# A change to a kernel

A Trainium2 kernel in raw Bass. Each change is traced through the code before it is run; then its result is given, and at the end why.

## The inputs

The reference program's inputs, by name, type and shape:

~~~text
x: float32 [10000, 1024]
src: int32 [5000]
dst: int32 [5000]
L0_gnn_rms_w: float32 [1024]
L0_gnn_W_down: float32 [1024, 256]
L0_gnn_Wl: float32 [256, 256]
L0_gnn_Wr: float32 [256, 256]
L0_gnn_att: float32 [4, 64]
L0_gnn_W_up: float32 [256, 1024]
L0_ffn_w1: float32 [64, 1024]
L0_ffn_b1: float32 [64]
L0_ffn_w2: float32 [1024, 64]
L0_ffn_b2: float32 [1024]
L1_gnn_W: float32 [1024, 1024]
L1_gnn_b: float32 [1024]
L1_ffn_w_gate: int32 [48, 1024]
L1_ffn_w_up: int32 [48, 1024]
L1_ffn_w_down: int32 [1024, 48]
~~~

## The kernel

This version passes the check below. Parts that the changes do not touch are left out, as marked.

~~~python
from contextlib import ExitStack
import concourse.bass as bass
from concourse import mybir
FP32 = mybir.dt.float32
BF16 = mybir.dt.bfloat16
FP16 = mybir.dt.float16
I32 = mybir.dt.int32
ALU = mybir.AluOpType
ACT = mybir.ActivationFunctionType
AX = mybir.AxisListType
RMAX = bass.bass_isa.ReduceOp.absmax
P = 128
N, D, E = 10000, 1024, 5000
HID, HEADS, FFN1, FFN2 = 256, 4, 64, 48
HD = HID // HEADS
KT = D // P
TPB = 4
BLK = TPB * P
NB = -(-N // BLK)
NP = NB * BLK
NT = NP // P
ET = -(-E // P)
EP = ET * P
UPROW = 64
LN_EPS, RMS_EPS, DEN_EPS = 1e-5, 1e-6, 1e-16
SLOPE, QP, MIN_RANGE = 0.2, 127.0, 1e-6
MAGIC = 1.5 * 2.0 ** 23
SKIP = float(2 ** 20)
FAR = -1.0e30
YSCALE, WMAX = 2.0 ** 10, 2.0 ** 12
LEAD = 16
class Chain:
    def __init__(self, eng, sem, base=0):
        self.eng, self.sem, self.base, self.n = eng, sem, base, 0
    def link(self, ins):
        self.n += 1
        ins.then_inc(self.sem, 1)
        self.eng.wait_ge(self.sem, self.base + self.n)
def rsqrt_rest(nc, ch, var, sd, r, tmp):
    ch.link(nc.vector.reciprocal(r, sd))
# ... lines 41 to 44 left out
def build(nc, x, xT, src_row, dst_row, src_col, dst_col, rms_w, W_down, Wl, Wr, att, W_up,
          w1T, b1, w2T, b2, gcnT, gcn_b, w_gateT, w_upT, w_downT, ident_in, out):
    T = nc.dram_tensor("node_rows", [NP, 2 * HID], FP32).ap()
    X1 = nc.dram_tensor("x1_rows", [NP, D], FP32).ap()
    X3 = nc.dram_tensor("x3_rows", [NP, D], FP32).ap()
    HP = nc.dram_tensor("h_rows", [NP, D], FP32).ap()
    DIS_D = nc.dram_tensor("dis_rows", [NP, 1], FP32).ap()
    by_src = nc.dram_tensor("by_src", [EP, 2], FP32).ap()
    sorted_key = [nc.dram_tensor(f"sorted_{n}", [EP, 1], FP32).ap() for n in ("src", "dst")]
    by_dst = nc.dram_tensor("by_dst", [EP, 2], FP32).ap()
    T_half = T.rearrange("n (h c) -> (n h) c", h=2)
    keep = ExitStack()
    used = []
    def maker(ctx):
        def sb(name, shape, dt=FP32):
            return ctx.enter_context(nc.sbuf_tensor(name, shape, dt))
        def ps(name, shape, dt=FP32):
            return ctx.enter_context(nc.psum_tensor(name, shape, dt))
        def sem(name):
            used.append(ctx.enter_context(nc.semaphore(name)))
            return used[-1]
        return sb, ps, sem
    def clear_used():
        with nc.Block() as block:
            @block.sync
            def _(sp):
                numbers = sorted(s.num for s in used)
                assert numbers == list(range(numbers[0], numbers[-1] + 1))
                sp.sem_clear(range(numbers[0], numbers[-1] + 1))
        used.clear()
    def rows(ap, i, b, width):
        return ap[bass.ds(i * (2 * BLK) + b * BLK, BLK), 0:width].rearrange("(j p) d -> p j d", p=P)
# ... lines 77 to 85 stand in the diff
        e127 = sbk("e127", [P, 1])
        scal = sbk("scal", [P, 16])
        w1q = sbk("w1q", [P, KT, FFN1], BF16)
        w2q = sbk("w2q", [FFN1 + 3, D], BF16)
        b1c = sbk("b1c", [FFN1, 2])
        with ExitStack() as ctx:
            sb, ps, sem = maker(ctx)
            SORT_FIRST, SORT_PER, HOT_PER = 4, 3, 5
            SORT_BLOCKS = (ET - SORT_FIRST) // SORT_PER
            assert SORT_BLOCKS % 2 == 0 and HOT_PER * (NB - SORT_BLOCKS) == ET
            scratch = sb("scratch", [P, EP], I32)
            junk = scratch[:, 0:EP // 2].bitcast(BF16)
            junk_act = scratch[:, EP // 2:EP].bitcast(BF16)
            key = [sb(f"key{k}", [P, EP]) for k in range(2)]
            col_int = [sb(f"col_int{k}", [P, ET], I32) for k in range(2)]
# ... lines 101 to 106 left out
            pos = [sb(f"pos{k}", [P, ET], I32) for k in range(2)]
            tri = sb("tri", [P, P])
            iota = sb("iota", [P, P])
            hi_int = sb("hi_int", [P, ET], I32)
            lo_int = sb("lo_int", [P, ET], I32)
# ... lines 112 to 141 left out
            s_chain = sem("project_chain")
# ... lines 143 to 181 left out
            with nc.Block() as block:
                @block.sync
                def _(sp):
                    for s in leads:
                        sp.sem_inc(s, LEAD)
# ... lines 187 to 192 left out
                    for k, (r, c) in enumerate(((src_row, src_col), (dst_row, dst_col))):
                        if k:
                            sp.wait_ge(s_conv, 1)
                        sp.dma_start(scratch[:, :], r.partition_broadcast(P)).then_inc(loaded[k], 16)
# ... lines 197 to 200 left out
                    def part(i, s, sorts, hots, more):
                        b = i * 2 + s
                        if more:
                            sp.wait_ge(s_xt_free, LEAD + b)
                            sp.dma_start(xt[:, 1 - s], xT[:, bass.ds((b + 1) * BLK, BLK)].rearrange(
                                "(k p) n -> p k n", p=P)).then_inc(s_xt[1 - s], 16)
                        sp.wait_ge(s_xb_free, b + 1)
                        sp.dma_start(xb[:, s], rows(x, i, s, D)).then_inc(s_xb[s], 16)
# ... lines 209 to 213 left out
                    with nc.allow_non_contiguous_dma(reason="one value of every node or edge"):
                        sp.dma_start(DIS_D.rearrange("(t p) o -> p (t o)", p=P), dis[:, :]).then_inc(s_end, 16)
                        sp.wait_ge(s_scat, 16 * 2 * ET)
                        for k, table in enumerate((by_src, by_dst)):
                            sp.dma_start(sorted_key[k], table[:, 0:1]).then_inc(s_end, 16)
# ... lines 219 to 221 left out
                def _(pool):
                    nc.gpsimd.memset(tri[:, :], 1.0).then_inc(s_const, 1)
                    nc.gpsimd.memset(e127[:, :], 0.0).then_inc(s_const, 1)
# ... lines 225 to 279 left out
                def _(act):
                    def sign(t):
                        act.wait_ge(s_shift, LEAD + t)
                        nc.scalar.activation(junk_act, key[1][:, :], ACT.Sign, bias=col[:, bass.ds(t, 1), 1:2].rearrange(
                            "p a b -> p (a b)"), scale=-1.0, accum_out=count[1][:, bass.ds(t, 1)]).then_inc(s_sign, 1)
                    def copy_xd(b, s):
                        for m in range(2):
                            act.wait_ge(s_xd, LEAD + b * 2 + m + 1)
                            act.wait_ge(s_lr, LEAD + b * TPB - TPB)
                            nc.scalar.activation(xdT[:, s, m, :], p_xd[:, s, m, :], ACT.Copy).then_inc(s_xde, 1)
                        act.sem_inc(s_xt_free, 1)
# ... lines 291 to 294 left out
                    def part(i, s, sorts, hots, more):
# ... lines 296 to 313 left out
                        act.dma_start(rows(T, i, s, 2 * HID), lr[:, s]).then_inc(s_lrfree[s], 16)
# ... lines 315 to 320 left out
                def _(dve):
# ... lines 322 to 327 left out
                    dve.sem_inc(s_wf, 1)
                    dve.wait_ge(loaded[0], 32)
                    ch.link(nc.vector.tensor_scalar(key[0][:, :], scratch[:, :], 0.25, None, ALU.add))
                    dve.sem_inc(s_conv, 1)
# ... lines 332 to 335 left out
                    dve.sem_inc(s_wc, 1)
# ... lines 337 to 343 left out
                    dve.sem_inc(s_key, 1)
# ... lines 345 to 348 left out
                    dve.sem_inc(s_xb_free, 2)
# ... lines 350 to 354 left out
                    STEPS = 8
                    base = ch.n
                    def rank(t, ch):
# ... lines 358 to 369 left out
                        dve.sem_inc(s_shift, 1)
# ... lines 371 to 375 left out
                    def finish_ranks(ch):
# ... lines 377 to 381 left out
                        dve.sem_inc(s_pos, 1)
# ... lines 383 to 395 left out
                        dve.sem_inc(s_b2, 1)
                    FINISH = 5 + 7 + 5
                    after = base + SORT_BLOCKS * per_sort + FINISH
                    def part(i, s, sorts, hots, more):
# ... lines 400 to 409 left out
                        dve.sem_inc(s_xb_free, 1)
# ... lines 411 to 417 left out
                        dve.sem_inc(s_var, 1)
# ... lines 419 to 423 left out
                        dve.sem_inc(s_r, 1)
                        for u in range(1, sorts):
                            rank(b * SORT_PER + SORT_FIRST + u, ch)
                        if hots:
                            dve.wait_ge(s_hist, LEAD + (b - SORT_BLOCKS) * HOT_PER)
                            for u in range(hots):
                                c1 = bass.ds((b - SORT_BLOCKS) * HOT_PER + u, 1)
                                nc.vector.tensor_scalar(one_lo[:, u, :], iota[:, :], lo[:, c1], None, ALU.is_equal)
                                nc.vector.tensor_scalar(one_hi[:, u, :], iota[:, 0:NT], hi[:, c1], None,
                                                        ALU.is_equal).then_inc(s_hot, 1)
                        assert ch.n == (per_sort if sorts else STEPS), ch.n
                    with dve.Fori(0, SORT_BLOCKS // 2) as i:
                        for s in range(2):
                            part(i, s, SORT_PER, 0, True)
                    ch = Chain(dve, s_chain, base + SORT_BLOCKS * per_sort)
                    finish_ranks(ch)
                    assert ch.n == FINISH, ch.n
                    with dve.Fori(SORT_BLOCKS // 2, NB // 2) as i:
                        for s in range(2):
                            part(i, s, 0, HOT_PER, True)
                    ch = Chain(dve, s_chain, after + (NB - SORT_BLOCKS) * STEPS)
                    dve.wait_ge(s_hist, LEAD + ET + 1)
                    nc.vector.tensor_scalar(deg[:, 0, :], hist[:, :], 1.0, None, ALU.add).then_inc(s_deg, 1)
                    dve.wait_ge(s_dsd, 1)
# ... lines 448 to 645 stand in the diff
            mean1 = sbn("mean1", [P, NT])
            r1 = sbn("r1", [P, NT])
            far1 = sbn("far1", [P, 2, NT])
            hT = sbn("hT", [FFN1, NP])
            hmax = sbn("hmax", [P, NB])
            whi = sbn("whi", [P, KT, D], FP16)
            wlo = sbn("wlo", [P, KT, D], FP16)
            gscale = sbn("gscale", [P, 2])
            with ExitStack() as ctx:
                mix(nc, maker(ctx), T, x, X1, W_up, gcnT, whi, wlo, gscale, ident, mean1, r1, far1)
            with ExitStack() as ctx:
                quant1(nc, maker(ctx), X1, identb, w1q, b1c, scal, mean1, r1, far1, hT, hmax)
            with ExitStack() as ctx:
                conv(nc, maker(ctx), rows, X1, X3, HP, gcn_b, whi, wlo, gscale, w2q, ident, dis, scal, hT, hmax)
        with ExitStack() as ctx:
# ... lines 661 to 666 stand in the diff
            dve.wait_ge(*x_ready(j))
        for h in range(2):
            last = nc.vector.bn_stats(st[:, j, h, :], xs[:, j, h * 512:(h + 1) * 512])
    ch.link(last)
    nc.vector.memset(small[:, 4, :], 0.0)
    for j in range(TPB):
        last = nc.vector.bn_aggr(mv[:, j, :], st[:, j])
    ch.link(last)
    ch.link(nc.vector.tensor_scalar(small[:, 0, :], mv[:, :, 1], LN_EPS, None, ALU.add))
    dve.sem_inc(s_var, 1)
# ... lines 677 to 679 left out
STAT_STEPS = 9
def run_blocks(eng, part, slots):
    with eng.Fori(0, NB // slots - 1) as i:
# ... lines 683 to 686 left out
def block_rows(ap, b, width):
    return ap[bass.ds(b * BLK, BLK), 0:width].rearrange("(j p) d -> p j d", p=P)
def mix(nc, made, T, x, X1, W_up, gcnT, whi, wlo, gscale, ident, mean1, r1, far1):
    sb, ps, sem = made
# ... lines 691 to 693 left out
    g = sb("g", [P, 2, TPB, HID])
# ... lines 695 to 701 left out
    carry = sb("carry_mix", [P, TPB])
# ... lines 703 to 710 left out
    s_chain = sem("mix_chain")
    s_g = [sem(f"g_loaded{s}") for s in range(2)]
# ... lines 713 to 722 left out
    with nc.Block() as block:
        @block.sync
        def _(sp):
            for s in leads:
                sp.sem_inc(s, LEAD)
            sp.dma_start(g[:, 0], block_rows(T, 0, HID)).then_inc(s_g[0], 16)
            sp.dma_start(wu[:, :, :], W_up.rearrange("(k p) n -> p k n", p=P)).then_inc(s_w, 16)
            def part(b, s, left):
                if left:
                    sp.wait_ge(s_t, LEAD + b * 2)
                    sp.dma_start(g[:, 1 - s], block_rows(T, b + 1, HID)).then_inc(s_g[1 - s], 16)
                sp.wait_ge(s_x_free, b + 1)
                sp.dma_start(xb[:, s], block_rows(x, b, D)).then_inc(s_x[s], 16)
            run_blocks(sp, part, 2)
        @block.gpsimd
        def _(pool):
# ... lines 739 to 742 left out
            for k in range(KT):
# ... lines 744 to 748 left out
                nc.gpsimd.tensor_tensor(wlo[:, k, :], wst[:, k, :], whi[:, k, :], ALU.subtract).then_inc(s_pool, 1)
            pool.wait_ge(s_pool, 3 * KT)
        @block.tensor
        def _(pe):
            def turn(b, s, loads):
                pe.wait_ge(s_g[s], loads)
# ... lines 755 to 776 left out
        def _(act):
            def copy(b, s):
                for m in range(2):
                    act.wait_ge(s_t, LEAD + b * 2 + m + 1)
                    act.wait_ge(s_p, LEAD + b * TPB - TPB)
                    nc.scalar.activation(gT[:, s, m, :], p_t[:, m, :], ACT.Copy).then_inc(s_te, 1)
            copy(0, 0)
            def part(b, s, left):
                if left:
                    copy(b + 1, 1 - s)
                act.wait_ge(s_var, b + 1)
                nc.scalar.activation(small[:, 1, :], small[:, 0, :], ACT.Sqrt).then_inc(s_sd, 1)
                act.wait_ge(s_x1, LEAD + b * TPB + TPB)
                act.dma_start(block_rows(X1, b, D), x1[:, s]).then_inc(s_out[s], 16)
# ... lines 791 to 794 left out
        def _(dve):
            dve.sem_inc(s_x_free, 2)
            STEPS = STAT_STEPS + 3
            OFFSET = 3
            def part(b, s, left):
# ... lines 800 to 811 left out
                dve.sem_inc(s_x_free, 1)
# ... lines 813 to 818 left out
                dve.sem_inc(s_var, 1)
# ... lines 820 to 834 left out
            dve.sem_inc(s_gsc, 1)
            assert ch.n == OFFSET
            run_blocks(dve, part, 2)
def quant1(nc, made, X1, identb, w1q, b1c, scal, mean1, r1, far1, hT, hmax):
    sb, ps, sem = made
    SLOTS = 4
# ... lines 841 to 849 left out
    s_chain = sem("quant_chain")
    s_top = sem("top_ready")
    s_topall = sem("top_all")
    s_x = [sem(f"q_x1_loaded{s}") for s in range(SLOTS)]
# ... lines 854 to 862 left out
    with nc.Block() as block:
        @block.sync
        def _(sp):
            for s in leads:
                sp.sem_inc(s, LEAD)
            for s in range(SLOTS - 1):
                sp.dma_start(xb[:, s], block_rows(X1, s, D)).then_inc(s_x[s], 16)
            def part(b, s, left):
                if left >= SLOTS - 1:
                    n = (s - 1) % SLOTS
                    sp.wait_ge(s_x_free, LEAD + b)
                    sp.dma_start(xb[:, n], block_rows(X1, b + SLOTS - 1, D)).then_inc(s_x[n], 16)
            run_blocks(sp, part, SLOTS)
        @block.gpsimd
        def _(pool):
            pool.wait_ge(s_top, 1)
            nc.gpsimd.partition_all_reduce(top[:, :], top[:, :], P, RMAX).then_inc(s_topall, 1)
# ... lines 880 to 891 left out
            def part(b, s, left):
                if left:
                    for j in range(TPB):
                        turn(b + 1, j)
                pe.wait_ge(s_te, LEAD + b * TPB + TPB)
                pe.wait_ge(s_hg, LEAD + b - 1)
                for k in range(KT):
                    last = nc.tensor.matmul(p_h[0:FFN1, s % 2, :], w1q[:, k, :], yT[:, s % 2, k, :], start=(k == 0),
                                            stop=(k == KT - 1))
                last.then_inc(s_h, 1)
            run_blocks(pe, part, SLOTS)
        @block.scalar
        def _(act):
            def copy(b, u):
                act.wait_ge(s_h, LEAD + b - 1)
                for j in range(TPB):
                    act.wait_ge(s_t, LEAD + b * TPB + j + 1)
                    nc.scalar.activation(yT[:, u, :, j * P:(j + 1) * P],
                                         p_t[:, j % 2, :].rearrange("p (k n) -> p k n", k=KT),
                                         ACT.Copy).then_inc(s_te, 1)
            copy(0, 0)
            def part(b, s, left):
                if left:
                    copy(b + 1, (s + 1) % 2)
                act.wait_ge(s_h, LEAD + b + 1)
                nc.scalar.activation(hT[:, bass.ds(b * BLK, BLK)], p_h[0:FFN1, s % 2, :], ACT.Gelu,
                                     bias=b1c[:, 1:2], scale=scal[0:FFN1, 5:6]).then_inc(s_hg, 1)
            run_blocks(act, part, SLOTS)
        @block.vector
        def _(dve):
# ... lines 922 to 927 left out
            nc.vector.tensor_reduce(top[:, :], a[:, :], AX.X, ALU.max).then_inc(s_top, 1)
# ... lines 929 to 936 left out
            base = ch.n
            def quantise(b, slot, loads):
# ... lines 939 to 949 left out
                dve.sem_inc(s_x_free, 1)
# ... lines 951 to 955 left out
            def part(b, s, left):
                if left:
                    quantise(b + 1, (s + 1) % SLOTS, (b - s) * 4 + (32 if s == SLOTS - 1 else 16))
                largest(b)
# ... lines 960 to 963 left out
def conv(nc, made, rows, X1, X3, HP, gcn_b, whi, wlo, gscale, w2q, ident, dis, scal, hT, hmax):
    sb, ps, sem = made
# ... lines 966 to 984 left out
    s_chain = sem("conv_chain")
# ... lines 986 to 1007 left out
    CHAIN = STAT_STEPS + 1
# ... lines 1009 to 1014 left out
    with nc.Block() as block:
        @block.sync
        def _(sp):
            for s in leads:
                sp.sem_inc(s, LEAD)
            sp.dma_start(brow[:, :], gcn_b.partition_broadcast(P)).then_inc(s_w, 16)
# ... lines 1021 to 1024 left out
            def part(i, s, front, _):
                b = i * 2 + s
                if front:
                    sp.wait_ge(s_x3[1 - s], LEAD + (i + s) * 16 * TPB)
                    sp.dma_start(xb[:, 1 - s], rows(X1, i + s, 1 - s, D)).then_inc(s_x[1 - s], 16)
                for j in range(TPB):
                    t = b * TPB + j
                    sp.wait_ge(s_fin, t + 1)
                    sp.dma_start(X3[bass.ds(t * P, P), :], xb[:, s, j, :]).then_inc(s_x3[s], 16)
# ... lines 1034 to 1037 left out
        def _(pool):
            nc.gpsimd.memset(ones[:, :], 1.0).then_inc(s_ones, 1)
            pool.wait_ge(s_top, 1)
            nc.gpsimd.partition_all_reduce(top[:, :], top[:, :], P, RMAX).then_inc(s_topall, 1)
# ... lines 1042 to 1083 left out
        def _(act):
# ... lines 1085 to 1092 left out
            def high(t, u):
                act.wait_ge(s_t, LEAD + t + 1)
                act.wait_ge(s_h, LEAD + t - 1)
                nc.scalar.activation(yhi[:, u, :], p_t[:, :], ACT.Copy).then_inc(s_hi, 1)
# ... lines 1097 to 1100 left out
            def part(i, s, front, _):
                b = i * 2 + s
                for j in range(TPB):
# ... lines 1104 to 1113 left out
                    nc.scalar.activation(hb[:, j, :], hb[:, j, :], ACT.Copy,
                                         scale=dis[:, bass.ds(t, 1)]).then_inc(s_hd, 1)
                    act.wait_ge(s_hd, t + 1)
                    act.dma_start(HP[bass.ds(t * P, P), :], hb[:, j, :]).then_inc(s_hp[j], 16)
# ... lines 1118 to 1121 left out
        def _(dve):
            ch = Chain(dve, s_chain)
            nc.vector.tensor_reduce(top[:, :], hmax[:, :], AX.X, ALU.max).then_inc(s_top, 1)
# ... lines 1125 to 1128 left out
            base = ch.n
# ... lines 1130 to 1148 left out
            def moments(bb, slot, last):
# ... lines 1150 to 1157 left out
                dve.sem_inc(s_var, 1)
# ... lines 1159 to 1164 left out
            def low(t, u):
                dve.wait_ge(s_hi, LEAD + t + 1)
                nc.vector.tensor_tensor(ylo[:, u, :], p_t[:, :], yhi[:, u, :], ALU.subtract).then_inc(s_lo, 1)
# ... lines 1168 to 1192 left out
def edges(nc, made, s_de, s_g, s_sct, X3, HP, DIS_D, by_src, sorted_src, e127):
    sb, ps, sem = made
    KB = sb("KB_e", [P, EP])
    cols = sb("cols_e", [P, 4, ET])
    prev = sb("prev_e", [P, 1 + ET])
    idx = sb("idx_e", [P, 3, ET], I32)
    de = sb("dis_e", [P, ET])
    H = sb("H_e", [P, 4, D])
    X = sb("X_e", [P, 4, D])
    OS = sb("OS_e", [P, 2, D])
    SM = sb("SM_e", [P, 2, 2, P])
    p_o = ps("p_o_e", [P, 2, D])
    s_in = sem("e_loaded")
    s_chain = sem("e_chain")
    s_idx = sem("e_indices")
    s_sm = sem("e_masks")
    s_o = sem("e_sums")
    s_oe = sem("e_sums_copied")
    s_res = sem("e_rows_ready")
    with nc.Block() as block:
        @block.sync
        def _(sp):
            for s in (s_oe, s_res):
                sp.sem_inc(s, LEAD)
            sp.dma_start(KB[:, :], sorted_src[:, 0].partition_broadcast(P)).then_inc(s_in, 16)
            with nc.allow_non_contiguous_dma(reason="one value of every edge"):
                sp.dma_start(cols[:, 0, :], sorted_src.rearrange("(t p) o -> p (t o)", p=P)).then_inc(s_in, 16)
                sp.dma_start(cols[:, 1, :], by_src.rearrange("(t p) o -> p t o", p=P)[:, :, 1]).then_inc(s_in, 16)
                sp.dma_start(cols[:, 2, 0:ET - 1], sorted_src[1:EP - P + 1].rearrange(
                    "(t p) o -> p (t o)", p=P)).then_inc(s_in, 16)
                sp.dma_start(cols[0:P - 1, 2, ET - 1:ET], sorted_src[EP - P + 1:EP]).then_inc(s_in, 16)
                sp.dma_start(cols[P - 1:P, 2, ET - 1:ET], sorted_src[0:1]).then_inc(s_in, 16)
# ... lines 1225 to 1252 left out
        def _(dve):
# ... lines 1254 to 1266 left out
            def masks(t, s):
                kb = KB[:, bass.ds(t * P, P)]
# ... lines 1269 to 1280 left out
        def _(act):
            with act.Fori(0, ET // 4) as i:
                for s in range(4):
                    t = i * 4 + s
                    act.wait_ge(s_o, t + 1)
                    act.wait_ge(s_res, LEAD + t)
                    nc.scalar.activation(OS[:, s % 2, :], p_o[:, s % 2, :], ACT.Copy).then_inc(s_oe, 1)
# ... lines 1288 to 1302 left out
def gated(nc, made, X3, w_gateT, w_upT, w_downT, ident, out):
    sb, ps, sem = made
    M = UPROW + FFN2
    SLOTS = 4
# ... lines 1307 to 1324 left out
    p_o = ps("p_o_g", [P, D])
# ... lines 1326 to 1330 left out
    s_chain = sem("gated_chain")
# ... lines 1332 to 1343 left out
    s_o = sem("g_out_in_psum")
    s_fin = sem("g_out_ready")
    leads = (*s_out, s_t, s_lo, s_hh, s_fin, s_gu)
    CHAIN = STAT_STEPS + 1
# ... lines 1348 to 1355 left out
    with nc.Block() as block:
# ... lines 1357 to 1366 left out
            def part(b, s, left):
                if left >= SLOTS - 1:
                    n = (s - 1) % SLOTS
                    sp.wait_ge(s_out[n], LEAD + (b - s) * 4 + (16 if s else 0))
                    sp.dma_start(xb[:, n], xrows(X3, b + SLOTS - 1)).then_inc(s_x[n], 16)
                sp.wait_ge(s_fin, LEAD + b * TPB + TPB)
                sp.dma_start(xrows(out, b), xb[:, s]).then_inc(s_out[s], 16)
# ... lines 1374 to 1377 left out
        def _(pool):
            nc.gpsimd.memset(wi[:, :, :], 0).then_inc(s_wz, 1)
            pool.wait_ge(s_top, 1)
            nc.gpsimd.partition_all_reduce(top[:, :], top[:, :], P, RMAX).then_inc(s_topall, 1)
# ... lines 1382 to 1409 left out
            def part(b, s, left):
                for j in range(TPB):
                    if left:
                        turn(b * TPB + TPB + j, j)
                    down(b, j, s % 2)
                if left:
                    gate_up(b + 1, (s + 1) % 2)
            run(pe, part)
        @block.scalar
        def _(act):
# ... lines 1420 to 1434 left out
            def front(b, slot):
                for j in range(TPB):
                    high(b, slot % 2, j)
                    if j < 2:
                        norm(b, slot, j + 2)
# ... lines 1440 to 1444 left out
            def part(b, s, left):
                if left:
                    norm(b + 1, (s + 1) % SLOTS, 0)
                    norm(b + 1, (s + 1) % SLOTS, 1)
                act.wait_ge(s_gu, LEAD + b + 1)
                nc.scalar.activation(hh[:, s % 2, :], p_g[0:FFN2, s % 2, :], ACT.Silu,
                                     scale=unscale[0:FFN2, 1:2]).then_inc(s_si, 1)
                if left:
                    front(b + 1, (s + 1) % SLOTS)
                if left > 1:
                    deviation(b + 2, s % 2)
            run(act, part)
        @block.vector
        def _(dve):
# ... lines 1459 to 1495 left out
            base = 2 * CHAIN
# ... lines 1497 to 1515 left out
            base2 = ch.n
# ... lines 1517 to 1567 left out
~~~

## The check

Each version is built for the chip and then run in the instruction-level simulator with its race detector on. The run must end, and the outputs must be finite and agree with the reference within bounds. A version can fail by a data race, a semaphore race, a deadlock, NaN or inf, wrong values, a read of memory that it has not written, or a refusal by the build. The simulator fills memory that was never written with NaN and refuses most reads of bytes that still belong to an earlier tile.

## Change 1, to the kernel above

~~~diff
--- before.py
+++ after.py
@@ -77,9 +77,9 @@
     with keep:
         sbk, _, _ = maker(keep)
         s_scat, s_sct, s_de, *more = [keep.enter_context(nc.semaphore(n)) for n in (
-            "scattered", "rows_scattered", "e_dis", "edge_rows0", "edge_rows1", *(f"e_rows{t}" for t in range(4)),
+            "scattered", "rows_scattered", "e_dis", *(f"edge_rows{t}" for t in range(4)), *(f"e_rows{t}" for t in range(4)),
             *(f"e_scattered{t}" for t in range(4)))]
-        s_gat, s_ge, s_sce = more[0:2], more[2:6], more[6:10]
+        s_gat, s_ge, s_sce = more[0:4], more[4:8], more[8:12]
         ident = sbk("ident", [P, P])
         identb = sbk("identb", [P, P], BF16)
         dis = sbk("dis", [P, NT])
@@ -448,198 +448,7 @@
                     rsqrt_rest(nc, ch, deg[:, 0, :], deg[:, 1, :], dis[:, :], deg[:, 2, :])
                     dve.sem_inc(s_dis, 1)
         with ExitStack() as ctx:
-            sb, ps, sem = maker(ctx)
-            XS = sb("XS", [P, ET, HID])
-            XLD = sb("XLD", [P, ET, HID])
-            KB = sb("KB", [P, EP])
-            a_row = sb("a_row", [P, HID])
-            lg = [sb(f"lg{k}", [HEADS, EP]) for k in range(4)]
-            step = sb("step", [HEADS, EP + 1], BF16)
-            cols = sb("cols", [P, 4, ET])
-            prev = sb("prev", [P, 1 + ET])
-            idx = sb("idx", [P, 4, ET], I32)
-            msg = sb("msg", [P, 2, 2 * HID])
-            lgc = sb("lgc", [P, 2, 2 * HEADS])
-            pw = sb("pw", [P, 3, ET * HEADS])
-            SM = sb("SM", [P, 2, 2, P])
-            OS = sb("OS", [P, 2, HID])
-            p_lg = ps("p_lg", [HEADS, 2, 4, P])
-            p_w = ps("p_w", [P, 3, ET * HEADS])
-            p_o = ps("p_o", [P, 2, 512])
-            s_in = sem("edges_loaded")
-            s_chain = sem("attend_chain")
-            s_idx = sem("attend_indices")
-            s_g = s_gat
-            s_lgc = sem("logits_ready")
-            s_lgt = sem("logits_turned")
-            s_lge = sem("logits_copied")
-            s_dif = sem("shifted_logits")
-            s_exp = sem("exps_ready")
-            s_sc = sem("scans_ready")
-            s_pt = sem("weights_turned")
-            s_v = sem("weighted_rows")
-            s_o = sem("sums_in_psum")
-            s_oe = sem("sums_copied")
-            s_res = sem("rows_ready")
-            NE = ET // 2
-            with nc.Block() as block:
-                @block.sync
-                def _(sp):
-                    for s in (s_lgt, s_lge, s_oe, s_res, s_o):
-                        sp.sem_inc(s, LEAD)
-                    sp.dma_start(KB[:, :], sorted_key[1][:, 0].partition_broadcast(P)).then_inc(s_in, 16)
-                    with nc.allow_non_contiguous_dma(reason="one value of every edge"):
-                        sp.dma_start(cols[:, 0, :], sorted_key[1].rearrange("(t p) o -> p (t o)", p=P)).then_inc(s_in, 16)
-                        sp.dma_start(cols[:, 1, :], by_dst.rearrange("(t p) o -> p t o", p=P)[:, :, 1]).then_inc(s_in, 16)
-                        sp.dma_start(cols[:, 2, 0:ET - 1], sorted_key[1][1:EP - P + 1].rearrange(
-                            "(t p) o -> p (t o)", p=P)).then_inc(s_in, 16)
-                        sp.dma_start(cols[0:P - 1, 2, ET - 1:ET], sorted_key[1][EP - P + 1:EP]).then_inc(s_in, 16)
-                        sp.dma_start(cols[P - 1:P, 2, ET - 1:ET], sorted_key[1][0:1]).then_inc(s_in, 16)
-                    sp.dma_start(a_row[:, :], att.partition_broadcast(P)).then_inc(s_in, 16)
-                @block.gpsimd
-                def _(pool):
-                    pool.wait_ge(s_idx, 1)
-                    for t in range(ET):
-                        s = t % 2
-                        if t >= 2:
-                            pool.wait_ge(s_lgc, t - 1)
-                        nc.gpsimd.indirect_dma_start(XS[:, t, :], None, T_half, bass.IndirectOffsetOnAxis(
-                            ap=idx[:, 1, t:t + 1], axis=0)).then_inc(s_g[s], 16)
-                        nc.gpsimd.indirect_dma_start(XLD[:, t, :], None, T_half, bass.IndirectOffsetOnAxis(
-                            ap=idx[:, 0, t:t + 1], axis=0)).then_inc(s_g[s], 16)
-                        nc.gpsimd.indirect_dma_start(msg[:, s, HID:2 * HID], None, T_half, bass.IndirectOffsetOnAxis(
-                            ap=idx[:, 2, t:t + 1], axis=0)).then_inc(s_g[s], 16)
-                    for t in range(ET):
-                        pool.wait_ge(s_res, LEAD + t + 1)
-                        nc.gpsimd.indirect_dma_start(
-                            T_half, bass.IndirectOffsetOnAxis(ap=idx[:, 3, t:t + 1], axis=0),
-                            XLD[:, t, :], None, bounds_check=2 * NP - 1, oob_is_err=False).then_inc(s_sct, 16)
-                    pool.wait_ge(s_sct, 16 * ET)
-                @block.scalar
-                def _(act):
-                    for k in range(2):
-                        act.wait_ge(s_dif, k + 1)
-                        nc.scalar.activation(lg[k][:, :], lg[k][:, :], ACT.Exp).then_inc(s_exp, 1)
-                    with act.Fori(0, NE) as i:
-                        for s in range(2):
-                            act.wait_ge(s_o, LEAD + i * 2 + s + 1)
-                            act.wait_ge(s_res, LEAD + i * 2 + s)
-                            nc.scalar.activation(OS[:, s, :], p_o[:, s, 0:HID], ACT.Copy).then_inc(s_oe, 1)
-                @block.vector
-                def _(dve):
-                    ch = Chain(dve, s_chain)
-                    dve.wait_ge(s_in, 16 * 7)
-                    ch.link(nc.vector.tensor_scalar(idx[:, 0, :], cols[:, 0, :], 2.0, None, ALU.mult))
-                    ch.link(nc.vector.tensor_scalar(idx[:, 1, :], cols[:, 1, :], 2.0, None, ALU.mult))
-                    ch.link(nc.vector.tensor_scalar(idx[:, 2, :], cols[:, 0, :], 2.0, 1.0, ALU.mult, ALU.add))
-                    dve.sem_inc(s_idx, 1)
-                    ch.link(nc.vector.memset(prev[:, 0:1], -1.0))
-                    ch.link(nc.vector.tensor_copy(prev[:, 1:1 + ET], cols[:, 0, :]))
-                    ch.link(nc.vector.memset(OS[:, :, :], 0.0))
-                    ch.link(nc.vector.tensor_tensor(cols[:, 3, :], cols[:, 0, :], cols[:, 2, :], ALU.is_equal))
-                    ch.link(nc.vector.tensor_scalar(cols[:, 3, :], cols[:, 3, :], SKIP, None, ALU.mult))
-                    ch.link(nc.vector.tensor_tensor(cols[:, 3, :], cols[:, 3, :], cols[:, 0, :], ALU.add))
-                    ch.link(nc.vector.tensor_scalar(idx[:, 3, :], cols[:, 3, :], 2.0, None, ALU.mult))
-                    ch.link(nc.vector.memset(step[:, :], 0.0))
-                    ch.link(nc.vector.tensor_tensor(step[:, 1:EP], KB[0:HEADS, 1:EP], KB[0:HEADS, 0:EP - 1],
-                                                    ALU.is_equal))
-                    ch.link(nc.vector.tensor_scalar(step[:, :], step[:, :], -FAR, FAR, ALU.mult, ALU.add))
-                    base = ch.n
-                    STEPS = 4
-                    with dve.Fori(0, NE) as i:
-                        for s in range(2):
-                            t = i * 2 + s
-                            ch = Chain(dve, s_chain, t * STEPS + base)
-                            dve.wait_ge(s_g[s], i * 48 + 48)
-                            ch.link(nc.vector.tensor_tensor(
-                                msg[:, s, 0:HID], XS[:, bass.ds(t, 1), :].rearrange("p o c -> p (o c)"),
-                                msg[:, s, HID:2 * HID], ALU.add))
-                            ch.link(nc.vector.tensor_tensor(
-                                msg[:, s, HID:2 * HID], XLD[:, bass.ds(t, 1), :].rearrange("p o c -> p (o c)"),
-                                msg[:, s, HID:2 * HID], ALU.add))
-                            ch.link(nc.vector.scalar_tensor_tensor(msg[:, s, :], msg[:, s, :], SLOPE, msg[:, s, :],
-                                                                   ALU.mult, ALU.max))
-                            ch.link(nc.vector.tensor_tensor(
-                                msg[:, s, :].rearrange("p (a c) -> p a c", a=2),
-                                msg[:, s, :].rearrange("p (a c) -> p a c", a=2),
-                                a_row[:, None, :].broadcast_to([P, 2, HID]), ALU.mult))
-                            dve.wait_ge(s_lgt, LEAD + t)
-                            nc.vector.tensor_reduce(lgc[:, s, :], msg[:, s, :].rearrange("p (a c) -> p a c", c=HD),
-                                                    AX.X, ALU.add).then_inc(s_lgc, 1)
-                            if s == 1:
-                                dve.wait_ge(s_lgt, LEAD + t + 1)
-                                for k in range(2):
-                                    last = nc.vector.tensor_copy(
-                                        lg[k][:, bass.ds(i * 2 * P, 2 * P)],
-                                        p_lg[:, k, 0:2, :].rearrange("h a e -> h (a e)"))
-                                last.then_inc(s_lge, 1)
-                    ch = Chain(dve, s_chain, base + STEPS * ET)
-                    dve.wait_ge(s_lge, LEAD + NE)
-                    ch.link(nc.vector.tensor_tensor_scan(lg[2][:, :], step[:, 0:EP], lg[0][:, :], FAR, ALU.add, ALU.max))
-                    ch.link(nc.vector.tensor_tensor_scan(lg[3][:, ::-1], step[:, 1:EP + 1][:, ::-1], lg[0][:, ::-1],
-                                                         FAR, ALU.add, ALU.max))
-                    ch.link(nc.vector.tensor_tensor(lg[2][:, :], lg[2][:, :], lg[3][:, :], ALU.max))
-                    ch.link(nc.vector.tensor_tensor(lg[2][:, :], lg[2][:, :], lg[1][:, :], ALU.max))
-                    for k in range(2):
-                        nc.vector.tensor_tensor(lg[k][:, :], lg[k][:, :], lg[2][:, :],
-                                                ALU.subtract).then_inc(s_dif, 1)
-                    ch.link(nc.vector.tensor_scalar(step[:, :], step[:, :], 0.0, None, ALU.is_ge))
-                    dve.wait_ge(s_exp, 2)
-                    ch.link(nc.vector.tensor_tensor_scan(lg[3][:, :], step[:, 0:EP], lg[0][:, :], 0.0, ALU.mult, ALU.add))
-                    ch.link(nc.vector.tensor_tensor(lg[3][:, :], lg[3][:, :], lg[1][:, :], ALU.add))
-                    ch.link(nc.vector.tensor_scalar(lg[3][:, :], lg[3][:, :], DEN_EPS, None, ALU.add))
-                    ch.link(nc.vector.reciprocal(lg[3][:, :], lg[3][:, :]))
-                    dve.sem_inc(s_sc, 1)
-                    dve.wait_ge(s_pt, 1)
-                    ch.link(nc.vector.tensor_copy(pw[:, :, :], p_w[:, :, :]))
-                    base2 = ch.n + base + STEPS * ET
-                    STEPS2 = 3
-                    def per_head(k, t):
-                        return pw[:, k, bass.ds(t * HEADS, HEADS)].unsqueeze(2).broadcast_to([P, HEADS, HD])
-                    def heads(ap):
-                        return ap.rearrange("p (h c) -> p h c", h=HEADS)
-                    with dve.Fori(0, NE) as i:
-                        for s in range(2):
-                            t = i * 2 + s
-                            ch = Chain(dve, s_chain, t * STEPS2 + base2)
-                            xs = XS[:, bass.ds(t, 1), :].rearrange("p o c -> p (o c)")
-                            xld = XLD[:, bass.ds(t, 1), :].rearrange("p o c -> p (o c)")
-                            kb = KB[:, bass.ds(t * P, P)]
-                            ch.link(nc.vector.tensor_tensor(heads(xs), heads(xs), per_head(0, t), ALU.mult))
-                            dve.wait_ge(s_o, LEAD + t)
-                            nc.vector.tensor_scalar(SM[:, s, 0, :], kb, cols[:, 0, bass.ds(t, 1)], None, ALU.is_equal)
-                            nc.vector.tensor_scalar(SM[:, s, 1, :], kb, prev[:, bass.ds(t, 1)], e127[:, 0:1],
-                                                    ALU.is_equal, ALU.mult).then_inc(s_v, 1)
-                            ch.link(nc.vector.tensor_tensor(heads(xld), heads(xld), per_head(1, t), ALU.mult))
-                            dve.wait_ge(s_oe, LEAD + t + 1)
-                            ch.link(nc.vector.tensor_tensor(xld, xld, OS[:, s, :], ALU.add))
-                            nc.vector.tensor_tensor(heads(xld), heads(xld), per_head(2, t), ALU.mult).then_inc(s_res, 1)
-                @block.tensor
-                def _(pe):
-                    with pe.Fori(0, NE) as i:
-                        for s in range(2):
-                            pe.wait_ge(s_lgc, i * 2 + s + 1)
-                            pe.wait_ge(s_lge, LEAD + i)
-                            for k in range(2):
-                                last = nc.tensor.transpose(p_lg[:, k, s, :], lgc[:, s, k * HEADS:(k + 1) * HEADS],
-                                                           ident[:, :])
-                            last.then_inc(s_lgt, 1)
-                    pe.wait_ge(s_sc, 1)
-                    for t in range(ET):
-                        for j, k in enumerate((0, 1, 3)):
-                            last = nc.tensor.transpose(p_w[:, j, t * HEADS:(t + 1) * HEADS],
-                                                       lg[k][:, t * P:(t + 1) * P], ident[0:HEADS, 0:HEADS])
-                    last.then_inc(s_pt, 1)
-                    with pe.Fori(0, NE) as i:
-                        for s in range(2):
-                            t = i * 2 + s
-                            pe.wait_ge(s_v, t + 1)
-                            nc.tensor.matmul(p_o[:, s, 0:HID], SM[:, s, 0, :],
-                                             XS[:, bass.ds(t, 1), :].rearrange("p o c -> p (o c)"),
-                                             start=True, stop=False)
-                            pe.wait_ge(s_oe, LEAD + t)
-                            nc.tensor.matmul(p_o[:, s, 0:HID], SM[:, s, 1, :], OS[:, 1 - s, :],
-                                             start=False, stop=True).then_inc(s_o, 1)
+            attend(nc, maker(ctx), T, T_half, by_dst, sorted_key[1], att, ident, e127, s_gat, s_sct)
         clear_used()
         with ExitStack() as node_ctx:
             sbn, _, _ = maker(node_ctx)
@@ -661,6 +470,239 @@
             edges(nc, maker(ctx), s_de, s_ge, s_sce, X3, HP, DIS_D, by_src, sorted_key[0], e127)
         with ExitStack() as ctx:
             gated(nc, maker(ctx), X3, w_gateT, w_upT, w_downT, ident, out)
+def attend(nc, made, T, T_half, by_dst, sorted_dst, att, ident, e127, s_g, s_sct):
+    sb, ps, sem = made
+    SLOTS = len(s_g)
+    NE = ET // 2
+    W = HID + HEADS
+    XS = sb("XS", [P, ET, W])
+    XLD = sb("XLD", [P, ET, HID])
+    R = sb("R", [P, SLOTS, 2, 2 * HID])
+    KB = sb("KB", [P, EP])
+    a_row = sb("a_row", [P, HID])
+    lg = [sb(f"lg{k}", [HEADS, EP]) for k in range(2)]
+    step = sb("step", [HEADS, EP + 1], BF16)
+    cols = sb("cols", [P, 4, ET])
+    prev = sb("prev", [P, 1 + ET])
+    idx = sb("idx", [P, 3, ET], I32)
+    msg = sb("msg", [P, 2, 2, HID])
+    lgc = sb("lgc", [P, SLOTS, 2, 2, HEADS])
+    LC = sb("LC", [P, ET, 2, HEADS])
+    PX = sb("PX", [P, ET, 2, HEADS])
+    peak = sb("peak", [P, ET, HEADS])
+    selfden = sb("selfden", [P, ET, HEADS])
+    den = sb("den", [P, 2, 2, HEADS])
+    SM = sb("SM", [P, 2, 2, 2, P])
+    OS = sb("OS", [P, 2, W])
+    p_lg = ps("p_lg", [HEADS, 2, 4, P])
+    p_w = ps("p_w", [P, 2, 512])
+    p_o = ps("p_o", [P, 4, 512])
+    s_in = sem("edge_ends_loaded")
+    s_in2 = sem("targets_loaded")
+    s_chain = sem("attend_chain")
+    s_idx = sem("attend_indices")
+    s_add = sem("messages_ready")
+    s_xc = sem("target_rows_kept")
+    s_lgc = sem("logits_ready")
+    s_lgt = sem("logits_turned")
+    s_lge = sem("logits_copied")
+    s_dif = sem("shifted_logits")
+    s_exp = sem("exps_ready")
+    s_sc = sem("scans_ready")
+    s_pt = sem("peaks_turned")
+    s_v = sem("weighted_rows")
+    s_o = sem("sums_in_psum")
+    s_oe = sem("sums_copied")
+    s_res = sem("rows_ready")
+    def tiles(ap, q):
+        return ap[:, bass.ds(q * 2, 2)]
+    def heads(ap):
+        return ap.rearrange("p a (h c) -> p a h c", h=HEADS)
+    def to_heads(ap):
+        return ap.unsqueeze(3).broadcast_to([P, 2, HEADS, HD])
+    with nc.Block() as block:
+        @block.sync
+        def _(sp):
+            for s in (s_lge, s_oe, s_res, s_o):
+                sp.sem_inc(s, LEAD)
+            with nc.allow_non_contiguous_dma(reason="one value of every edge"):
+                sp.dma_start(cols[:, 0, :], sorted_dst.rearrange("(t p) o -> p (t o)", p=P)).then_inc(s_in, 16)
+                sp.dma_start(cols[:, 1, :], by_dst.rearrange("(t p) o -> p t o", p=P)[:, :, 1]).then_inc(s_in, 16)
+                sp.dma_start(a_row[:, :], att.partition_broadcast(P)).then_inc(s_in2, 16)
+                sp.dma_start(KB[:, :], sorted_dst[:, 0].partition_broadcast(P)).then_inc(s_in2, 16)
+                sp.dma_start(cols[:, 2, 0:ET - 1], sorted_dst[1:EP - P + 1].rearrange(
+                    "(t p) o -> p (t o)", p=P)).then_inc(s_in2, 16)
+                sp.dma_start(cols[0:P - 1, 2, ET - 1:ET], sorted_dst[EP - P + 1:EP]).then_inc(s_in2, 16)
+                sp.dma_start(cols[P - 1:P, 2, ET - 1:ET], sorted_dst[0:1]).then_inc(s_in2, 16)
+        @block.gpsimd
+        def _(pool):
+            pool.wait_ge(s_idx, 1)
+            for q in range(NE):
+                r = q % SLOTS
+                if q >= SLOTS:
+                    pool.wait_ge(s_add, q - SLOTS + 1)
+                    pool.wait_ge(s_xc, q - SLOTS + 1)
+                for u in range(2):
+                    t = q * 2 + u
+                    nc.gpsimd.indirect_dma_start(XS[:, t, 0:HID], None, T_half, bass.IndirectOffsetOnAxis(
+                        ap=idx[:, 1, t:t + 1], axis=0)).then_inc(s_g[r], 16)
+                    nc.gpsimd.indirect_dma_start(R[:, r, u, :], None, T, bass.IndirectOffsetOnAxis(
+                        ap=idx[:, 0, t:t + 1], axis=0)).then_inc(s_g[r], 16)
+            for t in range(ET):
+                if t % 2 == 0:
+                    pool.wait_ge(s_res, LEAD + t // 2 + 1)
+                nc.gpsimd.indirect_dma_start(
+                    T_half, bass.IndirectOffsetOnAxis(ap=idx[:, 2, t:t + 1], axis=0),
+                    XLD[:, t, :], None, bounds_check=2 * NP - 1, oob_is_err=False).then_inc(s_sct, 16)
+            pool.wait_ge(s_sct, 16 * ET)
+        @block.scalar
+        def _(act):
+            with act.Fori(0, NE // SLOTS) as i:
+                for r in range(SLOTS):
+                    q = i * SLOTS + r
+                    act.wait_ge(s_g[r], i * 64 + 64)
+                    nc.scalar.activation(tiles(XLD, q), R[:, r, :, 0:HID], ACT.Copy).then_inc(s_xc, 1)
+                    act.wait_ge(s_lgc, q + 1)
+                    nc.scalar.activation(tiles(LC, q), lgc[:, r], ACT.Copy)
+                    act.wait_ge(s_lgt, q + 1)
+                    nc.scalar.activation(lg[0][:, bass.ds(q * 2 * P, 2 * P)],
+                                         p_lg[:, r % 2, 0:2, :].rearrange("h a e -> h (a e)"), ACT.Copy).then_inc(s_lge, 1)
+            act.wait_ge(s_dif, 1)
+            nc.scalar.activation(PX[:, :, :, :], LC[:, :, :, :], ACT.Exp).then_inc(s_exp, 1)
+            with act.Fori(0, NE // 2) as i:
+                for s in range(4):
+                    t = i * 4 + s
+                    act.wait_ge(s_o, LEAD + t + 1)
+                    nc.scalar.activation(OS[:, s % 2, :], p_o[:, s, 0:W], ACT.Copy).then_inc(s_oe, 1)
+        @block.vector
+        def _(dve):
+            ch = Chain(dve, s_chain)
+            dve.wait_ge(s_in, 32)
+            nc.vector.tensor_copy(idx[:, 0, :], cols[:, 0, :])
+            ch.link(nc.vector.tensor_scalar(idx[:, 1, :], cols[:, 1, :], 2.0, None, ALU.mult))
+            dve.sem_inc(s_idx, 1)
+            ch.link(nc.vector.memset(prev[:, 0:1], 0.0))
+            ch.link(nc.vector.tensor_scalar(prev[:, 1:1 + ET], cols[:, 0, :], 1.0, None, ALU.add))
+            ch.link(nc.vector.tensor_scalar(prev[:, :], prev[:, :], e127[:, 0:1], -1.0, ALU.mult, ALU.add))
+            ch.link(nc.vector.memset(OS[:, :, :], 0.0))
+            dve.wait_ge(s_in2, 16 * 5)
+            ch.link(nc.vector.tensor_tensor(cols[:, 3, :], cols[:, 0, :], cols[:, 2, :], ALU.is_equal))
+            ch.link(nc.vector.tensor_scalar(cols[:, 3, :], cols[:, 3, :], SKIP, None, ALU.mult))
+            ch.link(nc.vector.tensor_tensor(cols[:, 3, :], cols[:, 3, :], cols[:, 0, :], ALU.add))
+            ch.link(nc.vector.tensor_scalar(idx[:, 2, :], cols[:, 3, :], 2.0, None, ALU.mult))
+            ch.link(nc.vector.memset(step[:, :], 0.0))
+            ch.link(nc.vector.tensor_tensor(step[:, 1:EP], KB[0:HEADS, 1:EP], KB[0:HEADS, 0:EP - 1], ALU.is_equal))
+            ch.link(nc.vector.tensor_scalar(step[:, :], step[:, :], -FAR, FAR, ALU.mult, ALU.add))
+            base = ch.n
+            STEPS = 4
+            with dve.Fori(0, NE // SLOTS) as i:
+                for r in range(SLOTS):
+                    q = i * SLOTS + r
+                    ch = Chain(dve, s_chain, q * STEPS + base)
+                    dve.wait_ge(s_g[r], i * 64 + 64)
+                    nc.vector.tensor_tensor(msg[:, :, 0, :], tiles(XS, q)[:, :, 0:HID], R[:, r, :, HID:2 * HID],
+                                            ALU.add)
+                    ch.link(nc.vector.tensor_tensor(msg[:, :, 1, :], R[:, r, :, 0:HID], R[:, r, :, HID:2 * HID],
+                                                    ALU.add))
+                    dve.sem_inc(s_add, 1)
+                    ch.link(nc.vector.scalar_tensor_tensor(msg[:, :, :, :], msg[:, :, :, :], SLOPE, msg[:, :, :, :],
+                                                           ALU.mult, ALU.max))
+                    ch.link(nc.vector.tensor_tensor(
+                        msg[:, :, :, :].rearrange("p a k c -> p (a k) c"),
+                        msg[:, :, :, :].rearrange("p a k c -> p (a k) c"),
+                        a_row[:, None, :].broadcast_to([P, 4, HID]), ALU.mult))
+                    dve.wait_ge(s_lge, LEAD + q - SLOTS + 1)
+                    ch.link(nc.vector.tensor_reduce(
+                        lgc[:, r].rearrange("p a k h -> p (a k h)"),
+                        msg[:, :, :, :].rearrange("p a k (h c) -> p (a k h) c", c=HD), AX.X, ALU.add))
+                    dve.sem_inc(s_lgc, 1)
+            ch = Chain(dve, s_chain, base + STEPS * NE)
+            dve.wait_ge(s_lge, LEAD + NE)
+            ch.link(nc.vector.tensor_tensor_scan(lg[1][:, :], step[:, 0:EP], lg[0][:, :], FAR, ALU.add, ALU.max))
+            dve.sem_inc(s_sc, 1)
+            nc.vector.tensor_tensor_scan(lg[0][:, ::-1], step[:, 1:EP + 1][:, ::-1], lg[0][:, ::-1],
+                                         FAR, ALU.add, ALU.max).then_inc(s_sc, 1)
+            dve.wait_ge(s_pt, 2)
+            def turned(k):
+                return p_w[:, k, 0:ET * HEADS].rearrange("p (t h) -> p t h", h=HEADS)
+            ch.link(nc.vector.tensor_copy(peak[:, :, :], turned(0)))
+            ch.link(nc.vector.tensor_tensor(peak[:, :, :], peak[:, :, :], turned(1), ALU.max))
+            ch.link(nc.vector.tensor_tensor(peak[:, :, :], peak[:, :, :], LC[:, :, 1, :], ALU.max))
+            for k in range(2):
+                last = nc.vector.tensor_tensor(LC[:, :, k, :], LC[:, :, k, :], peak[:, :, :], ALU.subtract)
+            last.then_inc(s_dif, 1)
+            dve.wait_ge(s_exp, 1)
+            nc.vector.tensor_copy(XS[:, :, HID:W], PX[:, :, 0, :])
+            ch.link(nc.vector.tensor_scalar(selfden[:, :, :], PX[:, :, 1, :], DEN_EPS, None, ALU.add))
+            def front(q, s):
+                xs = heads(tiles(XS, q)[:, :, 0:HID])
+                xld = heads(tiles(XLD, q))
+                nc.vector.tensor_tensor(xs, xs, to_heads(tiles(PX, q)[:, :, 0, :]), ALU.mult)
+                kb = KB[:, bass.ds(q * 2 * P, 2 * P)].rearrange("p (a e) -> p a e", a=2)
+                dve.wait_ge(s_o, LEAD + q * 2 - 2)
+                nc.vector.tensor_tensor(SM[:, s, 0], kb, cols[:, 0, bass.ds(q * 2, 2)].unsqueeze(2).broadcast_to(
+                    [P, 2, P]), ALU.is_equal)
+                nc.vector.tensor_tensor(SM[:, s, 1], kb, prev[:, bass.ds(q * 2, 2)].unsqueeze(2).broadcast_to(
+                    [P, 2, P]), ALU.is_equal).then_inc(s_v, 1)
+                nc.vector.tensor_tensor(xld, xld, to_heads(tiles(PX, q)[:, :, 1, :]), ALU.mult)
+            STEPS2 = 2
+            base2 = base + STEPS * NE + ch.n
+            def back(q, s):
+                ch = Chain(dve, s_chain, q * STEPS2 + base2)
+                xld = heads(tiles(XLD, q))
+                sums = p_o[:, 2 * s:2 * s + 2, 0:HID]
+                dve.wait_ge(s_oe, LEAD + q * 2 + 2)
+                nc.vector.tensor_tensor(den[:, s], tiles(selfden, q), p_o[:, 2 * s:2 * s + 2, HID:W], ALU.add)
+                ch.link(nc.vector.tensor_tensor(tiles(XLD, q), tiles(XLD, q), sums, ALU.add))
+                ch.link(nc.vector.reciprocal(den[:, s], den[:, s]))
+                nc.vector.tensor_tensor(xld, xld, to_heads(den[:, s]), ALU.mult).then_inc(s_res, 1)
+            front(0, 0)
+            with dve.Fori(0, NE // 2 - 1) as i:
+                for s in range(2):
+                    front(i * 2 + s + 1, 1 - s)
+                    back(i * 2 + s, s)
+            front(NE - 1, 1)
+            back(NE - 2, 0)
+            back(NE - 1, 1)
+        @block.tensor
+        def _(pe):
+            with pe.Fori(0, NE // SLOTS) as i:
+                for r in range(SLOTS):
+                    q = i * SLOTS + r
+                    pe.wait_ge(s_lgc, q + 1)
+                    pe.wait_ge(s_lge, LEAD + q - 1)
+                    for u in range(2):
+                        last = nc.tensor.transpose(p_lg[:, r % 2, u, :], lgc[:, r, u, 0, :], ident[:, :])
+                    last.then_inc(s_lgt, 1)
+            for k in range(2):
+                pe.wait_ge(s_sc, k + 1)
+                for t in range(ET):
+                    last = nc.tensor.transpose(p_w[:, k, t * HEADS:(t + 1) * HEADS],
+                                               lg[1 - k][:, t * P:(t + 1) * P], ident[0:HEADS, 0:HEADS])
+                last.then_inc(s_pt, 1)
+            def within(t, s):
+                nc.tensor.matmul(p_o[:, s, 0:W], SM[:, s // 2, 0, s % 2, :],
+                                 XS[:, bass.ds(t, 1), :].rearrange("p o c -> p (o c)"), start=True, stop=False)
+            def carry(t, s):
+                pe.wait_ge(s_oe, LEAD + t)
+                nc.tensor.matmul(p_o[:, s, 0:W], SM[:, s // 2, 1, s % 2, :], OS[:, 1 - s % 2, :],
+                                 start=False, stop=True).then_inc(s_o, 1)
+            def part(q, s, more):
+                for u in range(2):
+                    carry(q * 2 + u, 2 * s + u)
+                    if more:
+                        if u == 0:
+                            pe.wait_ge(s_v, q + 2)
+                            pe.wait_ge(s_res, LEAD + q)
+                        within(q * 2 + 2 + u, 2 - 2 * s + u)
+            pe.wait_ge(s_v, 1)
+            within(0, 0)
+            within(1, 1)
+            with pe.Fori(0, NE // 2 - 1) as i:
+                for s in range(2):
+                    part(i * 2 + s, s, True)
+            part(NE - 2, 0, True)
+            part(NE - 1, 1, False)
 def block_stats(nc, ch, xs, st, mv, small, s_var, s_sd, want, dve, x_ready=None):
     for j in range(TPB):
         if x_ready is not None:
~~~

### Trace

1. The diff in order.
- Hunk 1: `s_gat` grows from two kept semaphores to four. `more` is resliced 0:4, 4:8, 8:12.
- Hunk 2: the inline attention block is replaced by a call to `attend`.
- Hunk 3: `attend` is new. Pairs of tiles (`q`) replace single tiles, and T rows are gathered whole into a 4-slot `R`. ACT fills `XLD` and `LC`. XS rows are 260 wide so the matmul also sums the weights. `p_o` has four banks, and the softmax division comes after the sums.

2. Counts. ET = 40, EP = 5120, NE = 20, SLOTS = 4, W = 260. The kept names are 3 + 4 + 4 + 4 = 15, so `more` has 12 entries. `s_ge` and `s_sce` keep four each, as before.

3. Space.
- PSUM: `p_lg` 2·4·128·4 B is 2 banks, `p_w` 2, `p_o` 4. That is exactly 8, each slot on a bank boundary, and 260 fp32 fits one bank.
- SBUF: XS 41600, XLD 40960, R 16384, KB 20480, two `lg` 40960, `step` 10242, and about 16.7 KB for the rest, so about 187 KB plus about 4 KB kept. The removed block held four `lg`, about 82 KB, and was larger. This closes well under 208 KiB.

4. Are the index and load waits complete? `s_in` gets two DMAs and DVE waits 32. `s_in2` gets `a_row`, KB and three parts of `cols[:, 2]`, and DVE waits 80. `idx[:, 0]` is written by an unlinked `tensor_copy`, and the link waits on the next DVE op. The Trainium skill's PSUM page calls the VectorE queue strict FIFO, so the later completion covers the earlier one. `s_idx` follows. `idx[:, 0]` = dst indexes T with 512-wide rows, and `idx[:, 1]` = 2·src indexes T_half. Both fit their tables.

5. `prev` is computed as (key + 1)·e127 − 1. Column 0 starts at 0 and becomes −1. The line that sets e127's nonzero entry is left out; the removed mask multiplied by the same column, so the new form gives the same row selection, with −1 matching no key elsewhere.

6. Gather slot reuse. Could trip q = 4 overwrite `R[:, 0]` too early? Pool waits `s_add` ≥ 1 and `s_xc` ≥ 1. `s_add` follows the link of the second message op, the last DVE reader. `s_xc` rides on ACT's copy, the other reader. Each slot receives four DMAs, 64 per trip, against `i * 64 + 64`. Both waiters have passed 64 before more increments for that slot are issued, so no partial sum of another trip can meet the wait.

7. Logit pipeline.
- DVE rewrites `lgc[:, r]` at q after `s_lge` ≥ LEAD + q − 3, so ACT has finished trip q − 4. That copy followed `s_lgt`, so PE has read it too.
- PE writes `p_lg[:, r % 2]` at q after LEAD + q − 1, so trip q − 2 has been copied out. Its other slot is another bank.
- At q = 0 the waits are 13 and 15, which only the lead of 16 can meet, since no trip has advanced.
- The last DVE wait is LEAD + 20. It also covers every LC copy, which precedes `s_lge`'s op in ACT's FIFO.

8. Chain numbers. Links before the loop: 1 for idx 1, 3 for `prev`, 1 for OS, 4 for `cols`/`idx[:, 2]`, 3 for `step`; base = 12. The loop has message, leaky, product, reduce: 4 = STEPS. It ends at 92. Then scan, copy, two maxes, `selfden`: 5, so base2 = 97. `back` links the add and the reciprocal: 2 = STEPS2. All agree.

9. Scans. Does the in-place backward scan destroy what PE reads? PE's k = 0 reads `lg[1]` after `s_sc` ≥ 1. Its k = 1 reads `lg[0]` after `s_sc` ≥ 2, which rides on the backward scan. The forward scan has finished by its link. Input and output share one reversed pattern, element onto element. DVE reads `p_w` after `s_pt` ≥ 2, with one PSUM input per op.

10. Exp. `s_dif` rides on the second subtract, and `s_exp` ≥ 1 precedes every PX read. XS columns 256:260 are written for all tiles before `front(0)`, whose `s_v` releases PE. No unwritten column reaches the 260-wide matmul; OS is zeroed over all 260.

11. PSUM slots in the second pass. PE at part(q) writes pair q + 1's banks, last used by pair q − 1. It waits `s_res` ≥ LEAD + q, so backs 0..q − 1 are done, including their reads of `p_o`; ACT's reads preceded these through `s_oe`. DVE's `back(q)` reads banks 2s and 2s + 1 after `s_oe` ≥ LEAD + 2q + 2, when both carries and both ACT copies are over. The four open groups sit in separate banks, so `start=True` in one does not clear another.

12. OS reuse. ACT's old wait on `s_res` is gone. Does anything still read OS late? DVE now adds from `p_o`, so only PE reads OS. ACT at tile t writes `OS[t % 2]` after carry(t). The reader of that half was carry(t − 1), earlier in PE's order. Nothing is exposed.

13. SM reuse: `front(q)` waits `s_o` ≥ LEAD + 2q − 2, so tiles up to 2q − 3, the slot's last users, are summed. PE waits `s_v` ≥ q + 2 before pair q + 1.

14. Unlinked `xld` product in `front`, read by `back`. The product comes after the op carrying `s_v`. For q = 0, `back(0)` waits `s_oe` ≥ LEAD + 2, needing carry(1). PE issues that after within(2), which waits `s_v` ≥ 2 from `front(1)`, later on DVE than the product. For q ≥ 1, `back(q − 1)` links stand between. At the end `back(18)` stands between `front(19)` and `back(19)`. In `back`, the add's link covers the earlier `den` add. It is ordered.

15. Deadlock? DVE runs front(q+1), back(q); PE part(q) needs front(q+1) and back(q−1); back(q) needs part(q); front(q+1) needs part(q−1). No cycle. Last trips: part(18) needs `s_v` ≥ 20 and gets it from `front(19)`; part(19) has no `within`. Pool's last scatter pair needs LEAD + 20, met by 20 backs.

16. Values. All edges of one target share the peak (prefix max, suffix max, self logit). The last edge of a run holds the sum within its tile plus the carry from partition 127, for rows and weights alike, so (self + sums)/(self + eps + weights) is the former result. Only that edge scatters; others get an index above the bound. Scatters into T follow all gathers through `s_res`.

17. Operands. The products in `front` have three free dimensions, such as [2, 4, 64] with a zero step; the skill's scalar-operand page gives `tensor_tensor` three 3-D patterns. `scalar_tensor_tensor` now takes [2, 2, 256], wholly contiguous; the Trainium skill does not say its pattern limit.

18. Weighing. No fault was found. The riskiest new access is DVE's direct read of `p_o` in `back` beside PE's refill; `pe.wait_ge(s_res, LEAD + q)` closes it. Residual doubt lies in operand shape limits. The forecast is a pass.

Verdict before the run: it passes the check (chance of passing: 84 in 100).

### Result

The version passed the check.

## Why change 1 passed

A near version failed with a data race:

~~~text
PsumBankConflict: PSUM bank conflict (core 0): PE WRITE(p_lg) and the earlier Activation READ(p_lg) both use PSUM bank 0, partitions 0-31, and nothing orders them: the earlier instruction is Activation instruction #204 and engine PE is only synchronized with Activation instructions through #201.
Prior Instruction I-2525 : ACT Activation out=[dt.float32@lg0_set:R[Activation_tmp_2523][[5120, 4], [1, 256]]] in=[dt.float32@p_lg_set:[[512, 4], [1, 256]], 0, 1, 0] func=ActivationFunctionType.Copy  update:S[logits_copied]++1
[cut]
~~~

From that version to this one:

~~~diff
--- before.py
+++ after.py
@@ -492,8 +492,8 @@
     peak = sb("peak", [P, ET, HEADS])
     selfden = sb("selfden", [P, ET, HEADS])
-    den = sb("den", [P, 2, HEADS])
+    den = sb("den", [P, 2, 2, HEADS])
     SM = sb("SM", [P, 2, 2, 2, P])
     OS = sb("OS", [P, 2, W])
-    p_lg = ps("p_lg", [HEADS, 2, 2, P])
+    p_lg = ps("p_lg", [HEADS, 2, 4, P])
     p_w = ps("p_w", [P, 2, 512])
     p_o = ps("p_o", [P, 4, 512])
@@ -567,5 +567,5 @@
                     act.wait_ge(s_lgt, q + 1)
                     nc.scalar.activation(lg[0][:, bass.ds(q * 2 * P, 2 * P)],
-                                         p_lg[:, r % 2].rearrange("h a e -> h (a e)"), ACT.Copy).then_inc(s_lge, 1)
+                                         p_lg[:, r % 2, 0:2, :].rearrange("h a e -> h (a e)"), ACT.Copy).then_inc(s_lge, 1)
             act.wait_ge(s_dif, 1)
             nc.scalar.activation(PX[:, :, :, :], LC[:, :, :, :], ACT.Exp).then_inc(s_exp, 1)
@@ -652,9 +652,9 @@
                 xld = heads(tiles(XLD, q))
                 sums = p_o[:, 2 * s:2 * s + 2, 0:HID]
-                dve.wait_ge(s_o, LEAD + q * 2 + 2)
-                nc.vector.tensor_tensor(den[:, :, :], tiles(selfden, q), p_o[:, 2 * s:2 * s + 2, HID:W], ALU.add)
+                dve.wait_ge(s_oe, LEAD + q * 2 + 2)
+                nc.vector.tensor_tensor(den[:, s], tiles(selfden, q), p_o[:, 2 * s:2 * s + 2, HID:W], ALU.add)
                 ch.link(nc.vector.tensor_tensor(tiles(XLD, q), tiles(XLD, q), sums, ALU.add))
-                ch.link(nc.vector.reciprocal(den[:, :, :], den[:, :, :]))
-                nc.vector.tensor_tensor(xld, xld, to_heads(den[:, :, :]), ALU.mult).then_inc(s_res, 1)
+                ch.link(nc.vector.reciprocal(den[:, s], den[:, s]))
+                nc.vector.tensor_tensor(xld, xld, to_heads(den[:, s]), ALU.mult).then_inc(s_res, 1)
             front(0, 0)
             with dve.Fori(0, NE // 2 - 1) as i:
~~~

The easiest place to break is the logit hand-over. At trip q PE waits for ACT's copies only with `pe.wait_ge(s_lge, LEAD + q - 1)`, so ACT has copied out trip q − 2, while its copy of trip q − 1 may still be reading `p_lg`. PE then writes slot `r % 2` and ACT reads the other slot. What keeps this right is `p_lg = ps("p_lg", [HEADS, 2, 4, P])`: one slot is 4·128·4 = 2048 bytes, a whole bank, so the two engines never share one. The copy takes only `p_lg[:, r % 2, 0:2, :]`; the other half is padding.

In the near version the shape was `[HEADS, 2, 2, P]`. Both slots together took 2048 bytes, one bank, under the same wait. The message names this pair: the PE write and the earlier ACT read of `p_lg`, both in bank 0, partitions 0-31. ACT runs three activations per trip, and #204 − #201 = 3, so PE was exactly one trip short.

The deciding rule is in the message and on the Trainium skill's PSUM page: two engines on one bank and quadrant must be ordered even at disjoint columns, and on trn2 such a collision raises an error. The passing version on a chip is not run.

The trace in hindsight. The forecast was right. Step 7 decided it: it read the wait as "trip q − 2 has been copied out" and added "Its other slot is another bank", which is the very fact that the near version lacked. Step 3's count, `p_lg` as two banks with each slot on a bank boundary, supports it.

One count is false, without effect on the result: step 11 speaks of "four open groups", but after the first two `within` calls each `within` follows a `carry` that closes a group, so at most two are open at once. The four `p_o` slots do lie in separate banks, so its conclusion stands.

Step 5 rested on the left-out line that sets the nonzero entry of `e127`, and step 17 left the pattern limit of `scalar_tensor_tensor` open. The pass settles the first, and for the second shows only that this wholly contiguous operand is accepted by the build and the simulator: the version was built and its values agreed.

To carry over. When a change lets one engine fill a PSUM slot while another still reads the neighbouring slot, compute each slot's bytes and check that the slots lie in different banks or quadrants; in one bank and quadrant even disjoint columns must be ordered after the neighbour's reader.
